# Start of the mixture-of-experts block: x2 transposes moved to other PSUM banks with first-group routing overlapped, and more banks for the last group's output transposes

A Trainium2 kernel in raw Bass, reviewed for correctness before it was run.

## The reference

~~~python
import numpy as np
import jax
import jax.numpy as jnp
def _softmax(x, axis=-1):
    return jax.nn.softmax(x, axis=axis)
def _gelu(x):
    return jax.nn.gelu(x, approximate=True)
def _silu(x):
    return jax.nn.silu(x)
def _sigmoid(x):
    return jax.nn.sigmoid(x)
def _layernorm(x, axis=-1, eps=1e-05):
    m = jnp.mean(x, axis=axis, keepdims=True)
    v = jnp.var(x, axis=axis, keepdims=True)
    return (x - m) / jnp.sqrt(v + eps)
def _scatter_add(tgt, idx, src, axis=0):
    return tgt.at[idx].add(src)
def _segment_sum(src, seg, n):
    return jax.ops.segment_sum(src, seg, n)
kernel_name = 'mk_decoder_postln_d1_seqx_r4_6bf86f'
def setup_inputs(seed: int=0):
    np.random.seed(seed)
    _w = jnp.asarray
    def _rec_inputs():
        import jax
        import jax.numpy as jnp
        _rk = jax.random.key(seed)
        x = 7.22e-05 + 1 * jax.random.normal(jax.random.fold_in(_rk, 1), (16, 100, 512), jnp.float32)
        _lenS = 100 - jax.random.randint(jax.random.fold_in(_rk, 7), (16,), 0, max(1, 100 // 4) + 1, jnp.int32)
        _lenS2 = 361 - jax.random.randint(jax.random.fold_in(_rk, 8), (16,), 0, max(1, 361 // 4) + 1, jnp.int32)
        _ctx_512P = jax.random.normal(jax.random.fold_in(_rk, 11), (16, 16, 128), jnp.float32)
        _ctx_512c = jax.random.dirichlet(jax.random.fold_in(_rk, 511), 0.3 * jnp.ones((16,), jnp.float32), (16, 361))
        _ctx_512t = jnp.einsum('bsk,bkd->bsd', _ctx_512c, _ctx_512P)
        _ctx_512t = _ctx_512t * jax.lax.rsqrt(jnp.mean(jnp.square(_ctx_512t)) + 1e-12) * 0.953939
        ctx_512 = -0.000514642 + 1.00011 * (_ctx_512t + 0.3 * jax.random.normal(jax.random.fold_in(_rk, 611), (16, 361, 128), jnp.float32))
        return (x, ctx_512)
    x, ctx_512 = _rec_inputs()
    def _L0_attn_setup():
        import jax, jax.numpy as jnp
        import numpy as np
        B, T, D = (2, 512, 512)
        HQ, HKV = (32, 8)
        HD = D // HQ
        G = HQ // HKV
        ROPE_BASE = 10000.0
        def _rope(q, k):
            t, d = (q.shape[2], q.shape[3])
            inv_freq = 1.0 / ROPE_BASE ** (jnp.arange(0, d, 2, dtype=jnp.float32) / d)
            ang = jnp.arange(t, dtype=jnp.float32)[:, None] * inv_freq[None, :]
            cos = jnp.concatenate([jnp.cos(ang), jnp.cos(ang)], axis=-1)[None, None]
            sin = jnp.concatenate([jnp.sin(ang), jnp.sin(ang)], axis=-1)[None, None]
            def rot_half(x):
                x1, x2 = jnp.split(x, 2, axis=-1)
                return jnp.concatenate([-x2, x1], axis=-1)
            return (q * cos + rot_half(q) * sin, k * cos + rot_half(k) * sin)
        key = jax.random.key(seed)
        ks = jax.random.split(key, 5)
        s = 0.02
        x = jax.random.normal(ks[0], (B, T, D), dtype=jnp.float32)
        Wq = jax.random.normal(ks[1], (D, D), dtype=jnp.float32) * s
        Wk = jax.random.normal(ks[2], (HKV * HD, D), dtype=jnp.float32) * s
        Wv = jax.random.normal(ks[3], (HKV * HD, D), dtype=jnp.float32) * s
        Wo = jax.random.normal(ks[4], (D, D), dtype=jnp.float32) * s
        return {'x': x, 'Wq': Wq, 'bq': jnp.zeros((D,), jnp.float32), 'Wk': Wk, 'bk': jnp.zeros((HKV * HD,), jnp.float32), 'Wv': Wv, 'bv': jnp.zeros((HKV * HD,), jnp.float32), 'Wo': Wo, 'bo': jnp.zeros((D,), jnp.float32)}
    _L0_attn_all = _L0_attn_setup()
    _L0_attn_in = {k: v for k, v in _L0_attn_all.items() if k in ('Wq', 'bq', 'Wk', 'bk', 'Wv', 'bv', 'Wo', 'bo')}
    del _L0_attn_all
    def _L0_xattn_setup():
        import jax, jax.numpy as jnp
        import numpy as np
        B, S, H, NH, L = (2, 512, 512, 16, 128)
        HD = H // NH
        key = jax.random.key(seed)
        k1, k2, k3, k4, k5 = jax.random.split(key, 5)
        scale = 0.02
        return {'q': jax.random.normal(k1, (B, S, H), dtype=jnp.float32), 'latent_kv': jax.random.normal(k2, (B, S, L), dtype=jnp.float32), 'Wq': jax.random.normal(k3, (H, H), dtype=jnp.float32) * scale, 'Wkv_expand': jax.random.normal(k4, (2 * H, L), dtype=jnp.float32) * scale, 'Wout': jax.random.normal(k5, (H, H), dtype=jnp.float32) * scale}
    _L0_xattn_all = _L0_xattn_setup()
    _L0_xattn_in = {k: v for k, v in _L0_xattn_all.items() if k in ('Wq', 'Wkv_expand', 'Wout')}
    del _L0_xattn_all
    def _L0_ffn_setup():
        import jax, jax.numpy as jnp
        import numpy as np
        B, S, D, E, TOPK = (4, 512, 512, 8, 2)
        key = jax.random.key(seed)
        k1, k2, k3 = jax.random.split(key, 3)
        x = jax.random.normal(k1, (B, S, D), dtype=jnp.float32)
        gate_w = jax.random.normal(k2, (E, D), dtype=jnp.float32) * 0.02
        expert_w = jax.random.normal(k3, (E, D, D), dtype=jnp.float32) / np.sqrt(D)
        expert_b = jnp.zeros((E, D), dtype=jnp.float32)
        return {'x': x, 'gate_w': gate_w, 'expert_w': expert_w, 'expert_b': expert_b}
    _L0_ffn_all = _L0_ffn_setup()
    _L0_ffn_in = {k: v for k, v in _L0_ffn_all.items() if k in ('gate_w', 'expert_w', 'expert_b')}
    del _L0_ffn_all
    return {'x': x, 'ctx_512': ctx_512, 'L0_attn_Wq': _L0_attn_in['Wq'], 'L0_attn_bq': _L0_attn_in['bq'], 'L0_attn_Wk': _L0_attn_in['Wk'], 'L0_attn_bk': _L0_attn_in['bk'], 'L0_attn_Wv': _L0_attn_in['Wv'], 'L0_attn_bv': _L0_attn_in['bv'], 'L0_attn_Wo': _L0_attn_in['Wo'], 'L0_attn_bo': _L0_attn_in['bo'], 'L0_xattn_Wq': _L0_xattn_in['Wq'], 'L0_xattn_Wkv_expand': _L0_xattn_in['Wkv_expand'], 'L0_xattn_Wout': _L0_xattn_in['Wout'], 'L0_ffn_gate_w': _L0_ffn_in['gate_w'], 'L0_ffn_expert_w': _L0_ffn_in['expert_w'], 'L0_ffn_expert_b': _L0_ffn_in['expert_b']}
def reference(x, ctx_512, L0_attn_Wq, L0_attn_bq, L0_attn_Wk, L0_attn_bk, L0_attn_Wv, L0_attn_bv, L0_attn_Wo, L0_attn_bo, L0_xattn_Wq, L0_xattn_Wkv_expand, L0_xattn_Wout, L0_ffn_gate_w, L0_ffn_expert_w, L0_ffn_expert_b):
    import jax
    import jax.numpy as jnp
    def _L0_attn_ref(x, Wq, bq, Wk, bk, Wv, bv, Wo, bo):
        import jax, jax.numpy as jnp
        import numpy as np
        B, T, D = (2, 512, 512)
        HQ, HKV = (32, 8)
        HD = D // HQ
        G = HQ // HKV
        ROPE_BASE = 10000.0
        def _rope(q, k):
            t, d = (q.shape[2], q.shape[3])
            inv_freq = 1.0 / ROPE_BASE ** (jnp.arange(0, d, 2, dtype=jnp.float32) / d)
            ang = jnp.arange(t, dtype=jnp.float32)[:, None] * inv_freq[None, :]
            cos = jnp.concatenate([jnp.cos(ang), jnp.cos(ang)], axis=-1)[None, None]
            sin = jnp.concatenate([jnp.sin(ang), jnp.sin(ang)], axis=-1)[None, None]
            def rot_half(x):
                x1, x2 = jnp.split(x, 2, axis=-1)
                return jnp.concatenate([-x2, x1], axis=-1)
            return (q * cos + rot_half(q) * sin, k * cos + rot_half(k) * sin)
        b, t, _ = x.shape
        Q = (x @ Wq.T + bq).reshape(b, t, HQ, HD).transpose(0, 2, 1, 3)
        K = (x @ Wk.T + bk).reshape(b, t, HKV, HD).transpose(0, 2, 1, 3)
        V = (x @ Wv.T + bv).reshape(b, t, HKV, HD).transpose(0, 2, 1, 3)
        Q, K = _rope(Q, K)
        K = jnp.repeat(K, G, axis=1)
        V = jnp.repeat(V, G, axis=1)
        scores = jnp.einsum('bhqd,bhkd->bhqk', Q, K) / np.sqrt(HD).astype(np.float32)
        w = jax.nn.softmax(scores, axis=-1)
        attn = jnp.einsum('bhqk,bhkd->bhqd', w, V)
        out = attn.transpose(0, 2, 1, 3).reshape(b, t, D)
        return out @ Wo.T + bo
    def _L0_xattn_ref(q, latent_kv, Wq, Wkv_expand, Wout):
        import jax, jax.numpy as jnp
        import numpy as np
        B, S, H, NH, L = (2, 512, 512, 16, 128)
        HD = H // NH
        b, sq, _ = q.shape
        sk = latent_kv.shape[1]
        qp = q @ Wq.T
        kv = latent_kv @ Wkv_expand.T
        k, v = jnp.split(kv, 2, axis=-1)
        qh = qp.reshape(b, sq, NH, HD).transpose(0, 2, 1, 3)
        kh = k.reshape(b, sk, NH, HD).transpose(0, 2, 1, 3)
        vh = v.reshape(b, sk, NH, HD).transpose(0, 2, 1, 3)
        inv_sqrt_d = 1.0 / jnp.sqrt(jnp.float32(HD))
        scores = jnp.einsum('bhqd,bhkd->bhqk', qh, kh) * inv_sqrt_d
        causal = jnp.tril(jnp.ones((sq, sk), dtype=bool))
        scores = jnp.where(causal, scores, jnp.finfo(scores.dtype).min)
        attn = jax.nn.softmax(scores, axis=-1)
        out = jnp.einsum('bhqk,bhkd->bhqd', attn, vh)
        out = out.transpose(0, 2, 1, 3).reshape(b, sq, H)
        return out @ Wout.T
    def _L0_ffn_ref(x, gate_w, expert_w, expert_b):
        import jax, jax.numpy as jnp
        import numpy as np
        B, S, D, E, TOPK = (4, 512, 512, 8, 2)
        batch_shape = x.shape[:-1]
        xf = x.reshape(-1, x.shape[-1])
        T = xf.shape[0]
        logits = jnp.einsum('td,ed->te', xf, gate_w)
        top_w, top_i = jax.lax.top_k(logits, TOPK)
        top_w = jax.nn.softmax(top_w.astype(jnp.float32), axis=-1).astype(x.dtype)
        gates = jnp.zeros((T, logits.shape[-1]), dtype=x.dtype)
        gates = gates.at[jnp.arange(T)[:, None], top_i].set(top_w)
        y = jnp.einsum('td,edo->eto', xf, expert_w) + expert_b[:, None, :]
        out = jnp.einsum('te,eto->to', gates, y)
        return out.reshape(*batch_shape, -1)
    x = _layernorm(x + _L0_attn_ref(x, L0_attn_Wq, L0_attn_bq, L0_attn_Wk, L0_attn_bk, L0_attn_Wv, L0_attn_bv, L0_attn_Wo, L0_attn_bo), axis=-1)
    x = _layernorm(x + _L0_xattn_ref(x, ctx_512, L0_xattn_Wq, L0_xattn_Wkv_expand, L0_xattn_Wout), axis=-1)
    x = _layernorm(x + _L0_ffn_ref(x, L0_ffn_gate_w, L0_ffn_expert_w, L0_ffn_expert_b), axis=-1)
    return x
_drawn_inputs = setup_inputs
def setup_inputs(seed=0):
    import zlib
    import numpy as np
    out = dict(_drawn_inputs(seed))
    spreads = {'L0_attn_bq': (0.0, 1.388),
     'L0_attn_bk': (0.0, 0.303),
     'L0_attn_bv': (0.0, 0.1),
     'L0_attn_bo': (0.0, 0.1),
     'L0_ffn_expert_b': (0.0, 0.1)}
    factors = {'L0_xattn_Wq': 2.87}
    for name, (base, spread) in spreads.items():
        noise = np.random.default_rng([zlib.crc32(name.encode()), seed]).standard_normal(out[name].shape)
        drawn = base * np.exp(spread * noise) if base else spread * noise
        out[name] = jnp.asarray(drawn.astype(out[name].dtype))
    for name, factor in factors.items():
        out[name] = (out[name] * factor).astype(out[name].dtype)
    return out
~~~

## The kernel before

This version passed the check below.

Parts that the change does not touch are left out, as marked.

~~~python
from contextlib import ExitStack
import concourse.bass as bass
from concourse import mybir
F32 = mybir.dt.float32
F32R = mybir.dt.float32r
U32 = mybir.dt.uint32
ALU = mybir.AluOpType
ACT = mybir.ActivationFunctionType
AX_X = mybir.AxisListType.X
B, T, D, P = 16, 100, 512, 128
KC = D // P
HQ, HKV, HD = 32, 8, 16
J = HQ // HKV
XH, XD = 16, 32
XC = 4
KVW = HKV * HD
QKW = D + KVW
QKVW = D + 2 * KVW
E = 8
EPS = 1e-5
SELF_SCALE = HD ** -0.5
CROSS_SCALE = XD ** -0.5
VPITCH = P + HD
XRECIPS = 6
GB = 4
NG = B // GB
GT = GB * T
LO = 32
def build_decoder(nc, x, xT, ctxT, w_qkv, b_qkv, w_o, b_o, w_xkv, w_xq, w_xo, w_gate, w_exp, b_exp,
                  rope_cos, rope_sin, ident_c, select_c, causal_c, causal_t_c, expert_ids_c, out):
    with ExitStack() as ctx:
        def sb(name, shape, dt=F32, stack=ctx):
            return stack.enter_context(nc.sbuf_tensor(name, shape, dt))
        def sem(name):
            return ctx.enter_context(nc.semaphore(name))
# ... lines 36 to 118 left out
        moe_zeroed = sem("moe_zeroed")
        gate_loaded = sem("gate_loaded")
        ids_loaded = sem("ids_loaded")
        eb_loaded = sem("eb_loaded")
# ... lines 123 to 144 left out
        summed_t = sem("summed_t")
        yt_done = sem("yt_done")
        ew_high = sem("ew_high")
        ew_split = sem("ew_split")
        fin_stats = sem("fin_stats")
        fin_mom = sem("fin_mom")
        fin_eps = sem("fin_eps")
        fin_rstd = sem("fin_rstd")
        fin_ready = sem("fin_ready")
        qkv_loaded = [sem(f"qkv_loaded{k}") for k in range(4)]
        w_loaded = {n: sem(f"w_loaded_{n}") for n in ("o", "xkv", "xq", "xo")}
        ew_loaded = [sem(f"ew_loaded{e}") for e in range(E)]
        fin_free = [sem(f"fin_free{i}") for i in range(GB)]
        banks = ctx.enter_context(nc.psum_tensor("banks", [P, 8, 512], F32))
        PJ = [banks[:, 0, :], banks[:, 1, :]]
        PT = [banks[:, 2, :], banks[:, 3, :]]
        PU = [banks[:, 4, :], banks[:, 5, :]]
        PO = [banks[:, 6, :], banks[:, 7, :]]
        TB = [banks[:, i, :] for i in (2, 3, 0, 1)]
        PY = [banks[:, 4 + i, :] for i in range(KC)]
        with ExitStack() as same_place:
            def room(name, shape, dt=F32):
                return sb(name, shape, dt, same_place)
            gT = room("gT", [P, NG, GT], F32R)
            gT_hi, gT_lo = gT[0:E], gT[LO:LO + E]
            sumT = room("sumT", [P, KC, GT])
            eb_in = sumT[0:E].rearrange("e c n -> e (c n)")[:, 0:D]
            eb_hi = room("eb_hi", [P, D], F32R)
            eb_lo = room("eb_lo", [P, D], F32R)
            spread = room("spread", [P, E], F32R)
            pick = room("pick", [T, 2, B, E])
            fin = room("fin", [T, GB, D])
            with ExitStack() as same_again:
                xg_in1 = sb("xg_in1", [P, KC, GB, T], F32, same_again)
            xg_lo1 = room("xg_lo1", [P, KC, GB, T], F32R)
        x2_full = sb("x2", [P, B, D])
        x2 = x2_full[0:T]
        w_landing = x2_full[:].rearrange("p b d -> p (b d)")
        ident = sb("ident", [P, P])
        ident_r = sb("ident_r", [P, P], F32R)
        minus_half = sb("minus_half", [T, 1])
        eps_col = sb("eps_col", [T, 1])
        def three_passes(out, a_hi, a_lo, b_hi, b_lo, first=True, last=True):
            nc.tensor.matmul(out, a_hi, b_hi, start=first, stop=False)
            nc.tensor.matmul(out, a_hi, b_lo, start=False, stop=False)
            return nc.tensor.matmul(out, a_lo, b_hi, start=False, stop=last)
        with ExitStack() as attn:
            def asb(name, shape, dt=F32):
                return sb(name, shape, dt, attn)
            weights = [("qkv", w_qkv, KC, QKVW), ("o", w_o, KC, D), ("xkv", w_xkv, 1, 2 * D),
                       ("xq", w_xq, KC, D), ("xo", w_xo, KC, D)]
# ... lines 196 to 258 left out
            def chunked(src):
                return src.rearrange("(c p) n -> p c n", p=P)
            def pipeline(eng, step):
                for it in range(3):
# ... lines 263 to 268 left out
            with nc.Block() as block:
                @block.sync
                def _(sp):
# ... lines 272 to 285 left out
                    for k in range(KC):
                        sp.dma_start(landing["qkv"][:, k], chunked(w_qkv)[:, k]).then_inc(qkv_loaded[k], 16)
                    for dst, src in ((ident, ident_c), (bias_qkv, b_qkv), (cos_t, rope_cos), (sin_t, rope_sin),
                                     (bias_o, b_o), (select_in, select_c), (causal_in, causal_c), (causal_t_in, causal_t_c)):
                        sp.dma_start(dst[:], src).then_inc(const_loaded, 16)
# ... lines 291 to 303 left out
                def _(act):
                    def copy(dst, src):
                        return nc.scalar.activation(dst, src, ACT.Copy)
                    def split_weight(n):
                        act.wait_ge(w_loaded[n], 16)
# ... lines 309 to 330 left out
                    act.wait_ge(const_loaded, 16 * 8)
                    copy(ident_r[:], ident[:]).then_inc(const_ready, 1)
                    copy(select[:], select_in[:]).then_inc(const_ready, 1)
                    copy(causal[:], causal_in).then_inc(const_ready, 1)
# ... lines 335 to 338 left out
                    def step(it, self_, cross, outp, more):
                        b, c, y = it, it - 1, it - 2
                        if self_:
                            for n in range(2):
                                act.wait_ge(qt_done, 2 * b + n + 1)
                                copy(qT[:, n], PJ[n][:, 0:4 * T]).then_inc(qt_read, 1)
                        if cross:
                            act.wait_ge(x1t_done, c + 1)
# ... lines 347 to 349 left out
                            act.wait_ge(xv_done, c + 1)
                            copy(xv_wide[:, :, 0:XD], PJ[1][0:T, :].rearrange("t (h d) -> t h d", d=XD))\
                                .then_inc(xv_copied, 1)
                        if self_:
                            act.wait_ge(ctx_loaded, 16 * b + 16)
                            copy(cT_hi[:], cT_in[:]).then_inc(c_high, 1)
                        if isinstance(it, int) and it == 0:
                            for n in ("o", "xkv", "xq"):
                                split_weight(n)
                        if more:
                            split_x(b + 1)
                        if cross:
                            act.wait_ge(xq_done, c + 1)
                            copy(xq_tok[:], PJ[0][0:T, :]).then_inc(xq_copied, 1)
                        if outp:
                            act.wait_ge(cross_norm, 4 * y + 4)
# ... lines 366 to 390 left out
                        if cross:
                            act.wait_ge(mxt_done, c + 1)
                            copy(xmaxT[:], PJ[1][:, 0:XC * T]).then_inc(mxt_read, 1)
                        if isinstance(it, int) and it == 1:
                            split_weight("xo")
# ... lines 396 to 479 left out
                def _(dve):
# ... lines 481 to 518 left out
                    def cross_reciprocals(half, first, last):
                        cols = slice(first * T, last * T)
                        v.reciprocal(xrecip[:, cols], PT[half][:, cols]).then_inc(xrecip_done, 1)
                    def cross_normalise(i):
                        at = 64 * (i % 2)
# ... lines 524 to 527 left out
                    def step(it, self_, cross, outp, more):
# ... lines 529 to 564 left out
                        if outp:
                            dve.wait_ge(wxo_done, y + 1)
                            dve.wait_ge(x1_kept, y + 1)
                            v.tensor_tensor(summed_y[:], PT[0][0:T, :], x1_old[:], ALU.add).then_inc(yres_added, 1)
                            dve.wait_ge(yres_added, y + 1)
                            v.bn_stats(ystats[:], summed_y[:]).then_inc(ystats_done, 1)
                            dve.wait_ge(const_ready, 12)
                            dve.wait_ge(ystats_done, y + 1)
# ... lines 573 to 609 left out
                        if self_:
# ... lines 611 to 615 left out
                            dve.wait_ge(res_added, b + 1)
                            v.bn_stats(stats[:], summed[:]).then_inc(stats_done, 1)
                            dve.wait_ge(const_ready, 12)
                            dve.wait_ge(stats_done, b + 1)
# ... lines 620 to 636 left out
                def _(pe):
                    mm = nc.tensor.matmul
                    def transposed(bank, tok):
                        for k in range(KC):
                            last = nc.tensor.transpose(bank[:, k * T:(k + 1) * T], tok[:, k * P:(k + 1) * P], ident[0:T, 0:T])
# ... lines 642 to 645 left out
                    def project_qkv(k):
                        last_q = project_chunk(PJ[0][0:T, :], xT_hi, xT_lo, "qkv", k)
                        last_kv = project_chunk(PJ[1][0:T, 0:2 * KVW], xT_hi, xT_lo, "qkv", k, slice(D, QKVW))
                        if k == KC - 1:
                            last_q.then_inc(q_done, 1)
# ... lines 651 to 665 left out
                    def step(it, self_, cross, outp, more):
                        b, c, y = it, it - 1, it - 2
                        if self_:
# ... lines 669 to 671 left out
                            for n in range(2):
                                for m in range(4):
                                    last = mm(PJ[n][:, m * T:(m + 1) * T], parts[:, (4 * n + m) * P:(4 * n + m + 1) * P],
                                              ident_r[0:T, 0:T], start=True, stop=True)
                                last.then_inc(qt_done, 1)
                        if cross:
                            pe.wait_ge(x1_ready, c + 1)
                            transposed(PO[1], x1).then_inc(x1t_done, 1)
                            if isinstance(it, int) and it == 1:
                                pe.wait_ge(w_ready, w_order["xkv"] + 1)
                            pe.wait_ge(c_split, c + 1)
                            three_passes(PU[1][0:T, :], cT_hi[:], cT_lo[:], w_hi["xkv"][:, 0, 0:D], w_lo["xkv"][:, 0, 0:D])\
                                .then_inc(xk_done, 1)
                        for g in range(HKV):
                            if g == 1 and cross:
                                if self_:
                                    pe.wait_ge(qt_read, 2 * b + 2)
                                three_passes(PJ[1][0:T, :], cT_hi[:], cT_lo[:], w_hi["xkv"][:, 0, D:2 * D],
                                             w_lo["xkv"][:, 0, D:2 * D]).then_inc(xv_done, 1)
                                if isinstance(it, int) and it == 1:
                                    pe.wait_ge(w_ready, w_order["xq"] + 1)
                            if self_:
# ... lines 694 to 705 left out
                            if cross and 1 <= g <= KC:
                                if g == 1:
                                    pe.wait_ge(x1t_split, c + 1)
                                last = project_chunk(PJ[0][0:T, :], x1T_hi, x1T_lo, "xq", g - 1)
                                if g == KC:
                                    last.then_inc(xq_done, 1)
                        if cross:
                            pe.wait_ge(xv_copied, c + 1)
                            pe.wait_ge(xq_copied, c + 1)
                            transposed(PJ[1], xq_tok).then_inc(xqt_done, 1)
                            transposed(PO[0], xk_tok).then_inc(xkt_done, 1)
                        if self_:
# ... lines 718 to 721 left out
                        if outp:
                            if isinstance(it, int) and it == 2:
                                pe.wait_ge(w_ready, w_order["xo"] + 1)
                            pe.wait_ge(oxt_split, y + 1)
                            for k in range(KC):
                                last = project_chunk(PT[0][0:T, :], oxT_hi, oxT_lo, "xo", k)
                            last.then_inc(wxo_done, 1)
                        def cross_scores(i):
                            bank = (PJ[0], PT[1])[i % 2]
                            if i >= 2:
                                pe.wait_ge(sx_max, 4 * c + i - 1)
                            mm(bank[0:T, 0:XC * T].rearrange("q (h k) -> q h k", h=XC), ident_r[0:T, 0:T],
                               causal[:].unsqueeze(1).to_broadcast([T, XC, T]), start=True, stop=False)
                            for h in range(XC):
                                last = mm(bank[0:T, h * T:(h + 1) * T], xqT_hi[:, h, i, :], xkT_hi[:, h, :],
                                          start=False, stop=h == XC - 1)
                            last.then_inc(sx_done, 1)
                        def scores_t(g):
                            gh, bank = g // 4, PU[g % 2][0:T, 0:J * T]
                            mm(bank, select[:, g:g + 1].to_broadcast([P, T]), maxT[:], start=True, stop=False)
                            mm(bank, kT[:, 0, gh, g % 4, :], qT[:, gh], start=False, stop=False)
                            mm(bank, kT[:, 1, gh, g % 4, :], qT[:, gh], start=False, stop=True)\
                                .then_inc(st_done, 1)
                        def values(g):
# ... lines 746 to 762 left out
                        if cross:
                            pe.wait_ge(sx_max, 4 * c + 4)
                            for h in range(4):
                                last = mm(PJ[1][:, h * T:(h + 1) * T], xrow_max[:, h, :], ident_r[0:T, 0:T], start=True, stop=True)
                            last.then_inc(mxt_done, 1)
                        if self_:
# ... lines 769 to 773 left out
                        def cross_scores_t(n):
                            bank = PU[n % 2][0:T, 0:XC * T].rearrange("k (s q) -> k s q", s=4)
                            mm(bank, ident_r[0:T, 0:T], causal_t[:].unsqueeze(1).to_broadcast([T, XC, T]), start=True, stop=False)
                            bank = PU[n % 2][0:T, 0:XC * T]
                            mm(bank, select[:, HKV + n:HKV + n + 1].to_broadcast([P, T]), xmaxT[:], start=False, stop=False)
                            three_passes(bank, xkT_hi[:, n, :], xkT_lo[:, n, :], xqT_hi[:, n], xqT_lo[:, n], False, True)\
                                .then_inc(stx_done, 1)
                        def cross_values(n):
                            pe.wait_ge(expx_done, 4 * c + n + 1)
                            for i in range(4):
                                last = mm(PT[n // 2][64 * (n % 2):64 * (n % 2) + 64, i * T:(i + 1) * T],
                                          xv_wide[:, XC * i + n, :], probs[:, n, i, :], start=True, stop=True)
                            last.then_inc(pvx_done, 1)
# ... lines 787 to 796 left out
                        if self_:
                            if isinstance(it, int) and it == 0:
                                pe.wait_ge(w_ready, w_order["o"] + 1)
                            pe.wait_ge(ot_split, b + 1)
# ... lines 801 to 815 left out
                    pipeline(pe, step)
        x2T = sb("x2T", [P, NG, GB, KC, T])
        ew_hi = [sb(f"ew_hi{e}", [P, KC, D], F32R) for e in range(E)]
        xg_hi = [sb(f"xg_hi{i}", [P, KC, GB, T], F32R) for i in range(2)]
        with ExitStack() as same_place:
            ew_in = [sb(f"ew_in{e}", [P, KC, D], F32, same_place) for e in range(E)]
            xg_in = [sb("xg_in0", [P, KC, GB, T], F32, same_place), xg_in1]
        ew_lo = [sb(f"ew_lo{e}", [P, KC, D], F32R) for e in range(E)]
        xg_lo = [sb("xg_lo0", [P, KC, GB, T], F32R), xg_lo1]
        gate_in = sb("gate_in", [P, KC, E])
        ids = sb("ids", [T, E])
        logits = sb("logits", [T, B, E])
        top = sb("top", [T, B, 8])
        top_at = sb("top_at", [T, B, 8], U32)
        top_atf = sb("top_atf", [T, B, 2])
        diff = sb("diff", [T, B])
        ex = sb("ex", [T, B])
        denom = sb("denom", [T, B])
        share = sb("share", [T, 2, B])
        gates = sb("gates", [T, B, E])
        fstats = sb("fstats", [T, GB, 6])
        fmoments = sb("fmoments", [T, GB, 2])
        fvar = sb("fvar", [T, GB])
        frstd = sb("frstd", [T, GB])
        def groups(eng, group):
            group(0)
            with eng.Fori(1, NG) as tg:
                group(tg)
        with nc.Block() as block:
            @block.sync
            def _(sp):
                def load_expert(e):
                    sp.dma_start(ew_in[e][:], w_exp.rearrange("e (c p) n -> e p c n", p=P)[e])\
                      .then_inc(ew_loaded[e], 16)
                sp.dma_start(gate_in[:], w_gate.rearrange("(c p) e -> p c e", p=P)).then_inc(gate_loaded, 16)
                load_expert(0)
                sp.dma_start(ids[:], expert_ids_c).then_inc(ids_loaded, 16)
                for e in range(1, E):
                    load_expert(e)
                sp.wait_ge(t2_done, B)
                sp.dma_start(eb_in, b_exp).then_inc(eb_loaded, 16)
                with sp.Fori(0, NG) as tg:
                    for i in range(GB):
                        sp.wait_ge(fin_ready, tg * GB + i + 1)
                        sp.dma_start(out[tg * GB + i], fin[:, i, :]).then_inc(fin_free[i], 16)
                for i in range(GB):
                    sp.wait_ge(fin_free[i], 16 * (NG + 1))
            @block.scalar
            def _(act):
                def copy(dst, src):
                    return nc.scalar.activation(dst, src, ACT.Copy)
                def high_expert(e):
                    act.wait_ge(ew_loaded[e], 16)
                    copy(ew_hi[e][:], ew_in[e][:]).then_inc(ew_high, 1)
                def logits_copy(g):
                    act.wait_ge(gate_done, g + 1)
                    copy(logits[:, g * GB:(g + 1) * GB], PT[0][0:T, 0:GB * E].rearrange("t (b e) -> t b e", b=GB))\
                        .then_inc(logits_ready, 1)
                    act.wait_ge(diff_done, g + 1)
                    nc.scalar.activation(ex[:, g * GB:(g + 1) * GB], diff[:, g * GB:(g + 1) * GB], ACT.Exp).then_inc(top_exp, 1)
                def gates_copy(g):
                    act.wait_ge(gt_done, g + 1)
                    copy(gT_hi[:, g], PT[1][0:E, 0:GT]).then_inc(gt_high, 1)
                for b in range(0, B, 2):
                    act.wait_ge(t2_done, b + 1)
                    copy(x2T[:, b // GB, b % GB], TB[b % 4][:, 0:KC * T]).then_inc(t2_even, 1)
                logits_copy(0)
                high_expert(0)
                act.wait_ge(moe_zeroed, 3)
                gates_copy(0)
                high_expert(1)
                def group(tg):
                    for e in range(E):
                        act.wait_ge(scaled, tg * E + e + 1)
                        copy(xg_hi[e % 2][:], xg_in[e % 2][:]).then_inc(xg_high, 1)
                        if isinstance(tg, int):
                            if e % 2 == 0 and 0 < e // 2 < NG:
                                logits_copy(e // 2)
                            if e % 2 == 1 and 0 < e // 2 < NG:
                                gates_copy(e // 2)
                            if e + 2 < E:
                                high_expert(e + 2)
                            if e == 4:
                                act.wait_ge(eb_loaded, 16)
                                copy(eb_hi[0:E], eb_in).then_inc(eb_high, 1)
                                copy(eb_hi[LO:LO + E], eb_in).then_inc(eb_high, 1)
                groups(act, group)
            @block.gpsimd
            def _(pool):
                pool.wait_ge(t2_done, B)
                nc.gpsimd.memset(gT[:].bitcast(F32), 0.0).then_inc(moe_zeroed, 1)
                nc.gpsimd.memset(eb_hi[:].bitcast(F32), 0.0).then_inc(moe_zeroed, 1)
                nc.gpsimd.memset(eb_lo[:].bitcast(F32), 0.0).then_inc(moe_zeroed, 1)
                nc.gpsimd.tensor_tensor(spread[:], ident[:, 0:E], ident[:, LO:LO + E], ALU.add).then_inc(eb_split, 1)
                for i in range(GB):
                    nc.gpsimd.memset(fin[:, i, 0:1], 0.0).then_inc(fin_free[i], 16)
                for e in range(E):
                    pool.wait_ge(ew_high, e + 1)
# ... lines 914 to 917 left out
                nc.gpsimd.tensor_tensor(eb_lo[0:E], eb_in, eb_hi[0:E].bitcast(F32), ALU.subtract).then_inc(eb_split, 1)
                with pool.Fori(0, NG) as tg:
                    for i in range(GB):
                        pool.wait_ge(fin_mom, tg * GB + i + 1)
                        nc.gpsimd.tensor_tensor(fvar[:, i:i + 1], fmoments[:, i, 1:2], eps_col[:], ALU.add)\
                            .then_inc(fin_eps, 1)
                        pool.wait_ge(fin_eps, tg * GB + i + 1)
                        nc.gpsimd.tensor_tensor(frstd[:, i:i + 1], fvar[:, i:i + 1], minus_half[:], ALU.pow)\
                            .then_inc(fin_rstd, 1)
            @block.vector
            def _(dve):
                v = nc.vector
                def route(g):
                    at = slice(g * GB, (g + 1) * GB)
                    dve.wait_ge(logits_ready, g + 1)
# ... lines 933 to 948 left out
                    dve.wait_ge(top_step, 8 * g + 4)
                    v.reciprocal(share[:, 0, at], denom[:, at]).then_inc(top_step, 1)
                    dve.wait_ge(top_step, 8 * g + 5)
                    v.tensor_tensor(share[:, 1, at], ex[:, at], share[:, 0, at], ALU.mult).then_inc(top_step, 1)
                    dve.wait_ge(top_step, 8 * g + 6)
                    for r in range(2):
                        v.tensor_tensor(pick[:, r, at], pick[:, r, at], share[:, r, at].unsqueeze(2).to_broadcast([T, GB, E]),
                                        ALU.mult).then_inc(top_step, 1)
                    dve.wait_ge(top_step, 8 * g + 8)
                    v.tensor_tensor(gates[:, at], pick[:, 0, at], pick[:, 1, at], ALU.add).then_inc(gates_ready, 1)
                def low_gates(g):
                    dve.wait_ge(gt_high, g + 1)
                    v.tensor_tensor(gT_lo[:, g], PT[1][0:E, 0:GT], gT_hi[:, g].bitcast(F32), ALU.subtract)\
                        .then_inc(gt_split, 1)
                for b in range(1, B, 2):
                    dve.wait_ge(t2_done, b + 1)
                    v.tensor_copy(x2T[:, b // GB, b % GB], TB[b % 4][:, 0:KC * T].rearrange("p (c t) -> p c t", c=KC))\
                        .then_inc(t2_odd, 1)
                route(0)
                low_gates(0)
                def scale(tg, e, fill=False):
                    n, s = tg * E + e, e % 2
                    dve.wait_ge(gb_done, n + 1)
                    if not fill:
                        dve.wait_ge(xg_used, n - 1)
                    v.tensor_tensor(xg_in[s][:], x2T[:, tg].rearrange("p b c t -> p c b t"),
                                    PJ[s][:, 0:GT].rearrange("p (b t) -> p b t", b=GB).unsqueeze(1)
                                    .to_broadcast([P, KC, GB, T]), ALU.mult).then_inc(scaled, 1)
                    dve.wait_ge(xg_high, n + 1)
                    v.tensor_tensor(xg_lo[s][:], xg_in[s][:], xg_hi[s][:].bitcast(F32), ALU.subtract)\
                        .then_inc(xg_split, 1)
                def add_residual(tg):
                    for oc in range(KC):
                        if oc < KC - 1:
                            dve.wait_ge(y_done, tg * (KC - 1) + oc + 1)
                        else:
                            dve.wait_ge(xg_used, tg * E + E)
                        v.tensor_tensor(sumT[:, oc].rearrange("p (b t) -> p b t", b=GB),
                                        PY[oc][:, 0:GT].rearrange("p (b t) -> p b t", b=GB), x2T[:, tg, :, oc, :], ALU.add)\
                            .then_inc(summed_t, 1)
                def normalise(tg, pair):
                    for i in (2 * pair, 2 * pair + 1):
                        dve.wait_ge(yt_done, tg * GB + i + 1)
                        v.bn_stats(fstats[:, i, :], PT[i % 2][0:T, :]).then_inc(fin_stats, 1)
                        dve.wait_ge(const_ready, 12)
                        dve.wait_ge(fin_stats, tg * GB + i + 1)
                        v.bn_aggr(fmoments[:, i, :], fstats[:, i, :]).then_inc(fin_mom, 1)
                    for i in (2 * pair, 2 * pair + 1):
                        dve.wait_ge(fin_rstd, tg * GB + i + 1)
                        dve.wait_ge(fin_free[i], 16 * (tg + 1))
                        v.tensor_scalar(fin[:, i, :], PT[i % 2][0:T, :], fmoments[:, i, 0:1], frstd[:, i:i + 1],
                                        ALU.subtract, ALU.mult).then_inc(fin_ready, 1)
                scale(0, 0, fill=True)
                scale(0, 1, fill=True)
                for e in range(2, E):
                    scale(0, e)
                    if e % 2 == 0 and e // 2 < NG:
                        route(e // 2)
                    if e % 2 == 1 and e // 2 < NG:
                        low_gates(e // 2)
                with dve.Fori(1, NG) as tg:
                    scale(tg, 0)
                    add_residual(tg - 1)
                    for e in range(1, E):
                        scale(tg, e)
                        if e == 2:
                            normalise(tg - 1, 0)
                        if e == 5:
                            normalise(tg - 1, 1)
                add_residual(NG - 1)
                normalise(NG - 1, 0)
                normalise(NG - 1, 1)
            @block.tensor
            def _(pe):
                mm = nc.tensor.matmul
                def gate_logits(g):
                    for b in range(g * GB, (g + 1) * GB):
                        for k in range(KC):
                            last = mm(PT[0][0:T, (b % GB) * E:(b % GB) * E + E], x2T[:, g, b % GB, k, :], gate_in[:, k, :],
                                      start=k == 0, stop=k == KC - 1)
                    last.then_inc(gate_done, 1)
                def transpose_gates(g):
                    pe.wait_ge(gates_ready, g + 1)
                    for i in range(GB):
                        last = nc.tensor.transpose(PT[1][0:E, i * T:(i + 1) * T], gates[:, g * GB + i, :], ident[0:T, 0:T])
                    last.then_inc(gt_done, 1)
                for b in range(B):
                    if b >= 4:
                        if b % 2 == 0:
                            pe.wait_ge(t2_even, (b - 4) // 2 + 1)
                        else:
                            pe.wait_ge(t2_odd, (b - 4) // 2 + 1)
                    for k in range(KC):
                        last = nc.tensor.transpose(TB[b % 4][:, k * T:(k + 1) * T], x2[:, b, k * P:(k + 1) * P], ident[0:T, 0:T])
                    last.then_inc(t2_done, 1)
                pe.wait_ge(gate_loaded, 16)
                pe.wait_ge(t2_even, B // 2)
                pe.wait_ge(t2_odd, B // 2)
                gate_logits(0)
                transpose_gates(0)
                pe.wait_ge(eb_split, 1)
                def spread_gates(tg, e, fill=False):
                    if not fill:
                        pe.wait_ge(scaled, tg * E + e - 1)
                    mm(PJ[e % 2][:, 0:GT], spread[:, e:e + 1].to_broadcast([P, P]), gT[:, tg], start=True, stop=True)\
                        .then_inc(gb_done, 1)
                def expert(tg, e):
                    pe.wait_ge(xg_split, tg * E + e + 1)
                    first = isinstance(tg, int) and tg == 0
                    if first:
                        pe.wait_ge(ew_split, e + 1)
                    for oc in range(KC):
                        cols, acc = slice(oc * P, (oc + 1) * P), PY[oc][:, 0:GT]
                        if e == 0 and not first:
                            pe.wait_ge(summed_t, (tg - 1) * KC + oc + 1)
                        if e == E - 1:
                            if first and oc == 0:
                                pe.wait_ge(eb_split, 2)
                            mm(acc, eb_hi[:, cols], gT[:, tg], start=False, stop=False)
                            mm(acc, eb_lo[:, cols], gT[:, tg], start=False, stop=False)
                        for k in range(KC):
                            last = three_passes(acc, ew_hi[e][:, k, cols], ew_lo[e][:, k, cols], xg_hi[e % 2][:, k], xg_lo[e % 2][:, k],
                                                e == 0 and k == 0, e == E - 1 and k == KC - 1)
                        if oc == KC - 1:
                            last.then_inc(xg_used, 1)
                        elif e == E - 1:
                            last.then_inc(y_done, 1)
                def back(tg, pair):
                    for i in (2 * pair, 2 * pair + 1):
                        if pair == 0:
                            pe.wait_ge(summed_t, tg * KC + KC)
                        else:
                            pe.wait_ge(fin_ready, tg * GB + i - 1)
                        for k in range(KC):
                            last = nc.tensor.transpose(PT[i % 2][0:T, k * P:(k + 1) * P], sumT[:, k, i * T:(i + 1) * T], ident[:])
                        last.then_inc(yt_done, 1)
                pe.wait_ge(gt_split, 1)
                spread_gates(0, 0, fill=True)
                for e in range(E):
                    if e + 1 < E:
                        spread_gates(0, e + 1, fill=e == 0)
                    else:
                        spread_gates(1, 0)
                    expert(0, e)
                    if e % 2 == 0 and 0 < e // 2 < NG:
                        transpose_gates(e // 2)
                    if e % 2 == 0 and e // 2 + 1 < NG:
                        gate_logits(e // 2 + 1)
                pe.wait_ge(gt_split, NG)
                with pe.Fori(1, NG - 1) as tg:
                    for e in range(E):
                        if e + 1 < E:
                            spread_gates(tg, e + 1)
                        else:
                            spread_gates(tg + 1, 0)
                        expert(tg, e)
# ... lines 1105 to 1108 left out
                for e in range(E):
                    if e + 1 < E:
                        spread_gates(NG - 1, e + 1)
                    expert(NG - 1, e)
                    if e == 0:
                        back(NG - 2, 0)
                    if e == 3:
                        back(NG - 2, 1)
                back(NG - 1, 0)
                back(NG - 1, 1)
def kernel(x, ctx_512, L0_attn_Wq, L0_attn_bq, L0_attn_Wk, L0_attn_bk, L0_attn_Wv, L0_attn_bv, L0_attn_Wo, L0_attn_bo,
           L0_xattn_Wq, L0_xattn_Wkv_expand, L0_xattn_Wout, L0_ffn_gate_w, L0_ffn_expert_w, L0_ffn_expert_b):
# ... lines 1121 to 1123 left out
    def q_order(w):
        return w.reshape(2, 4, J, HD, -1).transpose(0, 2, 1, 3, 4).reshape(D, -1)
    def x_order(w):
        return w.reshape(4, XC, XD, -1).transpose(1, 0, 2, 3).reshape(D, -1)
    def rows(v):
        return np.broadcast_to(np.asarray(v)[None, :], (T, v.shape[0]))
    x, ctx = np.asarray(x), np.asarray(ctx_512)
    wq, bq = q_order(np.asarray(L0_attn_Wq)), q_order(np.asarray(L0_attn_bq)[:, None])[:, 0]
# ... lines 1132 to 1141 left out
    arrays = {
# ... lines 1143 to 1156 left out
        "rope_sin": np.concatenate([-sin, sin], 1),
        "ident": np.eye(P, dtype=np.float32),
        "select": select,
        "causal": causal,
# ... lines 1161 to 1165 left out
    args = [nc.dram_tensor(k, v.shape, mybir.dt.from_np(v.dtype), kind="ExternalInput").ap() for k, v in arrays.items()]
    args.append(nc.dram_tensor("out", (B, T, D), F32, kind="ExternalOutput").ap())
    build_decoder(nc, *args)
    r = run_bass_kernel_spmd(nc, [arrays], core_ids=[0])
    return r.results[0]["out"]
~~~

## The change

The change takes the first group's routing off the critical path at the start of the expert block. The x2 transposes move to the four accumulator banks `PY`, which are idle until the first expert. Banks 2 and 3 are then free for the gate logits and gate transposes while the later x2 transposes are still running. At the tail, the last group's four back-transposes each get their own bank (`PT + PJ`), so the second pair no longer waits for the first pair to be normalised.

~~~diff
--- before.py
+++ after.py
@@ -159,10 +159,10 @@
         PJ = [banks[:, 0, :], banks[:, 1, :]]
         PT = [banks[:, 2, :], banks[:, 3, :]]
         PU = [banks[:, 4, :], banks[:, 5, :]]
         PO = [banks[:, 6, :], banks[:, 7, :]]
-        TB = [banks[:, i, :] for i in (2, 3, 0, 1)]
         PY = [banks[:, 4 + i, :] for i in range(KC)]
+        TB = PY
         with ExitStack() as same_place:
             def room(name, shape, dt=F32):
                 return sb(name, shape, dt, same_place)
             gT = room("gT", [P, NG, GT], F32R)
@@ -836,8 +836,12 @@
         fstats = sb("fstats", [T, GB, 6])
         fmoments = sb("fmoments", [T, GB, 2])
         fvar = sb("fvar", [T, GB])
         frstd = sb("frstd", [T, GB])
+        def last_group(tg):
+            return isinstance(tg, int) and tg == NG - 1
+        def back_bank(tg):
+            return PT + PJ if last_group(tg) else PT + PT
         def groups(eng, group):
             group(0)
             with eng.Fori(1, NG) as tg:
                 group(tg)
@@ -870,17 +874,21 @@
                 def logits_copy(g):
                     act.wait_ge(gate_done, g + 1)
                     copy(logits[:, g * GB:(g + 1) * GB], PT[0][0:T, 0:GB * E].rearrange("t (b e) -> t b e", b=GB))\
                         .then_inc(logits_ready, 1)
+                def top_exps(g):
                     act.wait_ge(diff_done, g + 1)
                     nc.scalar.activation(ex[:, g * GB:(g + 1) * GB], diff[:, g * GB:(g + 1) * GB], ACT.Exp).then_inc(top_exp, 1)
                 def gates_copy(g):
                     act.wait_ge(gt_done, g + 1)
                     copy(gT_hi[:, g], PT[1][0:E, 0:GT]).then_inc(gt_high, 1)
                 for b in range(0, B, 2):
                     act.wait_ge(t2_done, b + 1)
                     copy(x2T[:, b // GB, b % GB], TB[b % 4][:, 0:KC * T]).then_inc(t2_even, 1)
-                logits_copy(0)
+                    if b == GB:
+                        logits_copy(0)
+                    if b == GB + 2:
+                        top_exps(0)
                 high_expert(0)
                 act.wait_ge(moe_zeroed, 3)
                 gates_copy(0)
                 high_expert(1)
@@ -890,8 +898,9 @@
                         copy(xg_hi[e % 2][:], xg_in[e % 2][:]).then_inc(xg_high, 1)
                         if isinstance(tg, int):
                             if e % 2 == 0 and 0 < e // 2 < NG:
                                 logits_copy(e // 2)
+                                top_exps(e // 2)
                             if e % 2 == 1 and 0 < e // 2 < NG:
                                 gates_copy(e // 2)
                             if e + 2 < E:
                                 high_expert(e + 2)
@@ -963,9 +972,10 @@
                 for b in range(1, B, 2):
                     dve.wait_ge(t2_done, b + 1)
                     v.tensor_copy(x2T[:, b // GB, b % GB], TB[b % 4][:, 0:KC * T].rearrange("p (c t) -> p c t", c=KC))\
                         .then_inc(t2_odd, 1)
-                route(0)
+                    if b == GB + 1:
+                        route(0)
                 low_gates(0)
                 def scale(tg, e, fill=False):
                     n, s = tg * E + e, e % 2
                     dve.wait_ge(gb_done, n + 1)
@@ -986,18 +996,19 @@
                         v.tensor_tensor(sumT[:, oc].rearrange("p (b t) -> p b t", b=GB),
                                         PY[oc][:, 0:GT].rearrange("p (b t) -> p b t", b=GB), x2T[:, tg, :, oc, :], ALU.add)\
                             .then_inc(summed_t, 1)
                 def normalise(tg, pair):
+                    bank = back_bank(tg)
                     for i in (2 * pair, 2 * pair + 1):
                         dve.wait_ge(yt_done, tg * GB + i + 1)
-                        v.bn_stats(fstats[:, i, :], PT[i % 2][0:T, :]).then_inc(fin_stats, 1)
+                        v.bn_stats(fstats[:, i, :], bank[i][0:T, :]).then_inc(fin_stats, 1)
                         dve.wait_ge(const_ready, 12)
                         dve.wait_ge(fin_stats, tg * GB + i + 1)
                         v.bn_aggr(fmoments[:, i, :], fstats[:, i, :]).then_inc(fin_mom, 1)
                     for i in (2 * pair, 2 * pair + 1):
                         dve.wait_ge(fin_rstd, tg * GB + i + 1)
                         dve.wait_ge(fin_free[i], 16 * (tg + 1))
-                        v.tensor_scalar(fin[:, i, :], PT[i % 2][0:T, :], fmoments[:, i, 0:1], frstd[:, i:i + 1],
+                        v.tensor_scalar(fin[:, i, :], bank[i][0:T, :], fmoments[:, i, 0:1], frstd[:, i:i + 1],
                                         ALU.subtract, ALU.mult).then_inc(fin_ready, 1)
                 scale(0, 0, fill=True)
                 scale(0, 1, fill=True)
                 for e in range(2, E):
@@ -1037,16 +1048,17 @@
                         if b % 2 == 0:
                             pe.wait_ge(t2_even, (b - 4) // 2 + 1)
                         else:
                             pe.wait_ge(t2_odd, (b - 4) // 2 + 1)
+                    if b == GB + 2:
+                        pe.wait_ge(gate_loaded, 16)
+                        gate_logits(0)
                     for k in range(KC):
                         last = nc.tensor.transpose(TB[b % 4][:, k * T:(k + 1) * T], x2[:, b, k * P:(k + 1) * P], ident[0:T, 0:T])
                     last.then_inc(t2_done, 1)
-                pe.wait_ge(gate_loaded, 16)
+                transpose_gates(0)
                 pe.wait_ge(t2_even, B // 2)
                 pe.wait_ge(t2_odd, B // 2)
-                gate_logits(0)
-                transpose_gates(0)
                 pe.wait_ge(eb_split, 1)
                 def spread_gates(tg, e, fill=False):
                     if not fill:
                         pe.wait_ge(scaled, tg * E + e - 1)
@@ -1074,14 +1086,14 @@
                         elif e == E - 1:
                             last.then_inc(y_done, 1)
                 def back(tg, pair):
                     for i in (2 * pair, 2 * pair + 1):
-                        if pair == 0:
+                        if pair == 0 or last_group(tg):
                             pe.wait_ge(summed_t, tg * KC + KC)
                         else:
                             pe.wait_ge(fin_ready, tg * GB + i - 1)
                         for k in range(KC):
-                            last = nc.tensor.transpose(PT[i % 2][0:T, k * P:(k + 1) * P], sumT[:, k, i * T:(i + 1) * T], ident[:])
+                            last = nc.tensor.transpose(back_bank(tg)[i][0:T, k * P:(k + 1) * P], sumT[:, k, i * T:(i + 1) * T], ident[:])
                         last.then_inc(yt_done, 1)
                 pe.wait_ge(gt_split, 1)
                 spread_gates(0, 0, fill=True)
                 for e in range(E):
~~~

## The check

The check is the build for the chip, then a run in the instruction-level simulator with its race detector on. The run must end, and the outputs must be finite and agree with the reference within bounds. The ways it can end:

A. it passes
B. a data race: two accesses to the same memory (SBUF, PSUM or DRAM) that nothing orders, a PSUM bank conflict among them
C. a semaphore race: a wait that different increments can meet, or an increment or clear that is not ordered with a wait and can change what the wait sees
D. deadlock or hang: instructions wait on each other for ever, whether the build finds the cycle, the simulator stops, or the run times out
E. NaN or inf turns up in an output or on the way
F. wrong values: finite, but they differ from the reference by more than the check allows
G. a read of memory that was never written or still holds another tile's data, or an access out of bounds
H. the build refuses the kernel: no space, an operand or instruction that the hardware rules do not allow, or a check of the builder such as low-precision accumulation
I. the chip stops the program with an error

## The review, before the run

**x2T into gate_logits(0).** This is the place that deserves the least trust. `gate_logits(0)` reads `x2T[:, 0, 0..3]`. ACT writes blocks 0 and 2 (`t2_even`), and DVE writes blocks 1 and 3 (`t2_odd`). The old code waited for `t2_even` and `t2_odd` to reach `B // 2` first. The new code calls it inside the loop under `if b == GB + 2`, that is at b = 6.

The waits PE has passed by then are:
- b = 4: `t2_even >= 1` (block 0)
- b = 5: `t2_odd >= (5-4)//2+1 = 1` (block 1)
- b = 6: `t2_even >= 2` (block 2)

`t2_odd >= 2`, which covers block 3, is first waited for at b = 7. `gate_loaded` concerns only a DMA. ACT's path to `t2_even = 2` passes no DVE semaphore. So DVE's `tensor_copy` into `x2T[:, 0, 3]` and PE's read of it are unordered. The transposes of blocks 4 and 5 probably give the copy time to land, but that is timing, not an order.

**pick against x2.** `gT`, `sumT`, `eb_hi`, `eb_lo`, `spread`, `pick`, `fin` and `xg_lo1` are allocated in `same_place`. That stack closes before `x2_full` is allocated, so they lie under x2.
- The sizes per partition are 6400 + 6400 + 2048 + 2048 + 32 + 1024 + 8192 + 6400 = 32544 bytes. x2 takes 32768.
- Pool and SP respect the overlap with `wait_ge(t2_done, B)` before touching their rooms.
- `route(g)` writes `pick`. It used to run after DVE's b = 15 copy, hence after `t2_done >= 16`. It now runs at `b == GB + 1`, where DVE has seen only `t2_done >= 6`.
- `pick` starts at byte 16928, inside block 8 (16384 to 18432). Group 0's slices cover about columns 136–167 and 264–295 of `x2[:, 8]`.
- PE's transpose of block 8 waits only for `t2_even >= 3`. Nothing orders it against `route(0)`. If `pick` lands first, the token values are wrong as well.

**PSUM at the start.** `TB = PY` uses banks 4–7, and reuse four blocks later waits for the matching copy. `expert(0, 0)` writes `PY` only after both `B // 2` waits. Logits use bank 2 and gate transposes bank 3, both now apart from `TB`. `gate_logits(1)` overwrites bank 2 after the chain `logits_ready` → route → `gates_ready` → `transpose_gates(0)`. Safe.

**Deadlock.**
- ACT stops after its b = 4 copy for `gate_done`. PE's b = 6 point needs from ACT only `t2_even >= 2`, so this resolves.
- ACT's b = 6 copy needs `t2_done >= 7`, which PE reaches straight after the logits.
- `top_exps(0)` then waits for `diff_done` from DVE's `route(0)`, which needs only `logits_ready` and earlier work.
- PE's b = 11 waits for `t2_odd >= 4`, which follows `route(0)`. No cycle.

**Counts.** `gate_done`, `logits_ready`, `top_exp`, `gates_ready` and `t2_*` increment as often as before. Splitting `top_exps` out keeps one call per group. Safe.

**Last group.** `last_group` is true only for the Python int `NG - 1`. Loop values of `tg` and `back(NG - 2, …)` keep `PT + PT`, and both `back` and `normalise` use `back_bank`. The new use of `PJ` waits for `summed_t >= 16`. That increment follows every `scale` read of `PJ` and the previous group's `normalise` reads in DVE's program. Safe.

**Shapes and numerics.** Arithmetic, tile shapes and dtypes are unchanged. A `[T, 512]` fp32 back-transpose output fits one 2 KiB bank.

Closing the first suspicion would need a wait for `t2_odd >= 2`. Closing the second would need `pick` outside x2's space. Neither appears in the change.

Chances: A 3%, B 88%, C 1%, D 1%, E 1%, F 3%, G 2%, H 1%, I 0%.

Forecast: B

## The result

The version failed with a data race.

~~~text
RaceCondition: Single-core race (core 0)
READ(x2T) without proper synchronization with prior op WRITE(x2T) which is DVE instruction #778, but this READ is only synchronized with DVE instructions through #777.
Prior Instruction I-2980 : DVE TensorCopy wait:S[t2_done]>=4 out=[dt.float32@x2T_set+1200:[[6400, 128], [1, 400]]] in=[dt.float32@banks_set+3584:[[4096, 128], [1, 400]]]  update:S[t2_odd]++1
Current Instruction I-3408 :  PE Matmult out=[dt.float32@banks_set+1048:[[4096, 100], [1, 8]]] in=[dt.float32@gate_in_set:[[32, 128], [1, 8]], dt.float32@x2T_set+1200:[[6400, 128], [1, 100]]] start_tensor_calc=True stop_tensor_calc=False tile_size=(128, 128) tile_position=(0, 0) 
~~~

## The repair

A later version passed the same check. Against the failing version:

~~~diff
--- before.py
+++ after.py
@@ -159,26 +159,26 @@
         PJ = [banks[:, 0, :], banks[:, 1, :]]
         PT = [banks[:, 2, :], banks[:, 3, :]]
         PU = [banks[:, 4, :], banks[:, 5, :]]
         PO = [banks[:, 6, :], banks[:, 7, :]]
         PY = [banks[:, 4 + i, :] for i in range(KC)]
         TB = PY
         with ExitStack() as same_place:
             def room(name, shape, dt=F32):
                 return sb(name, shape, dt, same_place)
+            pick = room("pick", [T, 2, B, E])
             gT = room("gT", [P, NG, GT], F32R)
             gT_hi, gT_lo = gT[0:E], gT[LO:LO + E]
             sumT = room("sumT", [P, KC, GT])
             eb_in = sumT[0:E].rearrange("e c n -> e (c n)")[:, 0:D]
             eb_hi = room("eb_hi", [P, D], F32R)
             eb_lo = room("eb_lo", [P, D], F32R)
             spread = room("spread", [P, E], F32R)
-            pick = room("pick", [T, 2, B, E])
             fin = room("fin", [T, GB, D])
             with ExitStack() as same_again:
                 xg_in1 = sb("xg_in1", [P, KC, GB, T], F32, same_again)
             xg_lo1 = room("xg_lo1", [P, KC, GB, T], F32R)
         x2_full = sb("x2", [P, B, D])
         x2 = x2_full[0:T]
         w_landing = x2_full[:].rearrange("p b d -> p (b d)")
         ident = sb("ident", [P, P])
         ident_r = sb("ident_r", [P, P], F32R)
@@ -1045,18 +1045,19 @@
                     last.then_inc(gt_done, 1)
                 for b in range(B):
                     if b >= 4:
                         if b % 2 == 0:
                             pe.wait_ge(t2_even, (b - 4) // 2 + 1)
                         else:
                             pe.wait_ge(t2_odd, (b - 4) // 2 + 1)
                     if b == GB + 2:
                         pe.wait_ge(gate_loaded, 16)
+                        pe.wait_ge(t2_odd, GB // 2)
                         gate_logits(0)
                     for k in range(KC):
                         last = nc.tensor.transpose(TB[b % 4][:, k * T:(k + 1) * T], x2[:, b, k * P:(k + 1) * P], ident[0:T, 0:T])
                     last.then_inc(t2_done, 1)
                 transpose_gates(0)
                 pe.wait_ge(t2_even, B // 2)
                 pe.wait_ge(t2_odd, B // 2)
                 pe.wait_ge(eb_split, 1)
                 def spread_gates(tg, e, fill=False):
~~~

## Which parts matter

Each of these was run through the same check:

- only the part of the repair at lines 168 to 168 (from `gT = room("gT", [P, NG, GT], F32R)`) of the failing version: was refused by the build ("ValueError: Tensor name 'pick' already used (TensorDebugInfo(tensor_name='pick', format='NHCW', shape=VecI64([100, 2, 16, 8]))) /   line 1181, in kernel: build_decoder(nc, *args) /   line 176, in build_decoder: pick = room("pick", [T, 2, B, E])")
- only the part of the repair at lines 1054 to 1054 (from `gate_logits(0)`) of the failing version: failed with a data race ("RaceCondition: Single-core race (core 0) / WRITE(pick) without proper synchronization with prior op READ(x2) which is PE instruction #3538, but this WRITE is only synchronized with PE instructions through #3528. / Prior Instruction I-3424 :  PE Matmult out=[dt.float32@banks_set+2148:[[4096, 128], [1, 100]]] in=[dt.float32@ident_set:[[128, 100], [1, 100]], dt.float32@x2_set+4224:[[8192, 100], [1, 128]]] start_tensor_calc=True stop_tensor_calc=True is_transpose=True tile_size=(128, 128) tile_position=(0, 0) ")
- the repair without its part at lines 175 to 175 (from `pick = room("pick", [T, 2, B, E])`) of the failing version: was refused by the build ("ValueError: Tensor name 'pick' already used (TensorDebugInfo(tensor_name='pick', format='NHCW', shape=VecI64([100, 2, 16, 8]))) /   line 1182, in kernel: build_decoder(nc, *args) /   line 176, in build_decoder: pick = room("pick", [T, 2, B, E])")
- the repair without its part at lines 1054 to 1054 (from `gate_logits(0)`) of the failing version: failed with a data race, as before

## Why

**First fault: block 3 of x2T.** The change calls `gate_logits(0)` inside PE's transpose loop under `if b == GB + 2`, at b = 6. Before, the call stood after waits for `t2_even` and `t2_odd` to reach `B // 2`.

At b = 6 PE has waited for `t2_even >= 1`, `t2_odd >= 1` and `t2_even >= 2`. Those cover blocks 0, 1 and 2. `gate_logits(0)` also reads block 3, which DVE writes with its second `t2_odd` increment. PE first waits for that value at b = 7, which is too late.

The message gives exactly this pair:
- The prior op is the DVE copy that waits for `t2_done` >= 4. It writes x2T at element 1200 = 3 × 400, and its source 3584 = 7 × 512 is bank 7, which is `TB[3]`. That is trip b = 3.
- The current op writes 1048 = 2 × 512 + 24, column 24 of bank 2. It reads x2T at 1200 with `start_tensor_calc=True`, so it is the k = 0 matmul of block 3.
- PE was synchronised with DVE through #777 and needed #778, one copy short.

**Second fault: pick under x2.** `pick` began at byte 16928 of the room that x2 is laid over, inside block 8. `route(0)` now runs at DVE's `b == GB + 1`, when PE may not yet have transposed block 8.

With only the added wait, the check failed on WRITE(pick) against READ(x2) at 4224 = 8 × 512 + 128, that is block 8, k = 1. Group 0's first slice covers columns 136 to 167 of that block, within chunk 128 to 255.

The numbers 3528 and 3538 fit too, if only PE's matmuls and transposes are counted. `logits_ready` orders DVE behind the last gate matmul. Four transposes for block 6, four for block 7 and two for block 8 make ten.

**The repair.** `pe.wait_ge(t2_odd, GB // 2)` makes PE wait for block 3's copy before `gate_logits(0)`. This is a real order. It cannot lock, because that copy needs only `t2_done >= 4`, which PE has already given.

Allocating `pick` first puts its 1024 bytes under the first half of block 0. Block 0's transposes finish before the `t2_done >= 6` that DVE waits for ahead of `route(0)`. That too is a real order; the overlap remains but is no longer live.

Both are needed. The wait alone leaves the pick race, and the repair without the wait fails "with a data race, as before". The added and the removed `pick` line are one move: the two runs that added the new line and kept the old one were refused for a duplicate name, which says nothing about races. Removing the old line alone was not run.

`TB = PY`, `top_exps` and the `back_bank` lines were not altered by the repair, and the repaired version passed with them.

**Not settled.** The pick write in the second message is not printed, and part of `route` is left out, so the exact instruction is unknown. No run shows whether any output value was wrong.

## On a chip

Both faults can do harm on a chip: the gate matmul could read block 3 before DVE's copy lands, and `pick` could overwrite tokens of block 8 before PE transposes them. This rests on the code and on the Trainium skill's "Trainium Architecture — The Big Picture", which says that engines run independently and that unsynchronised access to the same memory is a real hazard. How often the timing would go wrong on a chip was not run.

## The review in hindsight

The review was right, in letter and in place. The deciding step was listing the waits PE had passed at b = 6 with their values and noticing that "`t2_odd >= 2`, which covers block 3, is first waited for at b = 7". The tool reported that very pair first.

The second suspicion was also confirmed by a run. The byte sum putting `pick` at 16928, inside block 8, predicted columns 136–167, and the tool named a read of columns 128 to 255 of that block.

One real flaw: "Closing the second would need `pick` outside x2's space" is too strict. The repair keeps `pick` under x2 but moves it to block 0, whose readers are finished by the `t2_done >= 6` that the review itself had quoted for DVE. The same per-block reasoning would have shown this cheaper cure.

## What to carry to other kernels

When work is moved earlier into a loop, list every block it reads and match each one to a wait already passed at that trip. Where even and odd blocks are written by different engines, count the two semaphores separately.
Then check the memory that the moved work writes: a buffer laid over another may have been protected only by the old, later position. Work out its byte offset and which trip still reads those bytes.
After one race is repaired, look for the next, since a run may report just one of several; here the added wait alone exposed a second race.
